# A change to a kernel

A Trainium2 kernel in raw Bass. Each change is traced through the code before it is run; then its result is given, and at the end why.

## The kernel

This version passes the check below. Parts that the changes do not touch are left out, as marked.

~~~python
from contextlib import ExitStack
import numpy as np
import concourse.bass as bass
from concourse import mybir
P = 128
# ... lines 6 to 11 stand in the diff
G4 = 4
GN = G4 * P
HEADS = 4
BIG = 1.0e30
START = -1.0e29
EPS = 1e-5
SLOPE = 0.2
HALF = P // 2
# ... lines 20 to 25 stand in the diff
AX = mybir.AxisListType
ENG = mybir.EngineType
ds = bass.ds
def padded(n_nodes, n_edges):
    nodes = -(-(n_nodes + CW) // GN) * GN
    tiles = -(-n_edges // (P * 2 * C)) * 2 * C
    return nodes, tiles
class Names:
    pass
class Chain:
    def __init__(self, eng, sem, before=0):
        self.eng, self.sem, self.before, self.n = eng, sem, before, 0
    def add(self, ins):
        ins.then_inc(self.sem, 1)
        self.n += 1
        return ins
    def wait(self):
        self.eng.wait_ge(self.sem, self.before + self.n)
    def step(self, ins):
        self.add(ins)
        self.wait()
# ... lines 47 to 51 left out
def new_semaphore(nc, m, name):
    semaphore = nc.alloc_semaphore(name)
    m.semaphores.append(semaphore)
    return semaphore
# ... lines 56 to 59 left out
def make_constants(pool, m, chain, ready):
    ch = Chain(pool, chain)
# ... lines 62 to 64 left out
    ch.step(pool.affine_select(out=m.ident[:], in_=m.ident[:], compare_op=ALU.not_equal, fill=1.0,
                               base=0, pattern=[[-1, P]], channel_multiplier=1))
# ... lines 67 to 69 left out
def setup_phase(nc, k, m, early):
    T, NP, N = k.T, k.NP, k.N
    with ExitStack() as ctx:
        sb = lambda n, s, d: ctx.enter_context(nc.sbuf_tensor(n, s, d))
        sem = lambda n: new_semaphore(nc, m, n)
# ... lines 75 to 83 left out
        loaded = sem("su_loaded")
        lo_ready = sem("su_lo_ready")
        chain = sem("su_chain")
# ... lines 87 to 100 left out
            def _(pool):
                pool.wait_ge(early.idx_loaded, 16)
                gather_straight(pool, k, m, early, k.table[0], 0, IN_SETUP)
# ... lines 104 to 148 left out
    return next(n for n, (first, last) in enumerate(slabs(k)) if first <= g < last)
def load_x(sp, k, m, x_from, x_loaded):
    for n, (first, last) in enumerate(slabs(k)):
        cols = slice(first * G4, last * G4)
        sp.dma_start(m.x[:, cols, :], x_from.rearrange("(n p) d -> p n d", p=P)[:, cols, :]).then_inc(x_loaded[n], 16)
def add_bias(pool, k, m, bias, x_loaded, biased):
    for n, (first, last) in enumerate(slabs(k)):
# ... lines 156 to 159 left out
def norm_phase(nc, k, m, name, table=None, x_from=None, x_to=None, early=None):
    NB, NG = k.NB, k.NG
    with ExitStack() as ctx:
        sb = lambda n, s, d: ctx.enter_context(nc.sbuf_tensor(name + n, s, d))
        sem = lambda n: new_semaphore(nc, m, name + n)
# ... lines 165 to 170 left out
        chain, var_ready, std_ready, shift_ready = sem("chain"), sem("var_ready"), sem("std_ready"), sem("shift_ready")
# ... lines 172 to 200 left out
                def _(pool):
                    make_constants(pool, m, constants_chain, constants)
# ... lines 203 to 255 left out
def attention_tables_phase(nc, k, m, ad, early):
    NG, NB = k.NG, k.NB
    with ExitStack() as ctx:
        sb = lambda n, s, d: ctx.enter_context(nc.sbuf_tensor("at_" + n, s, d))
        sem = lambda n: new_semaphore(nc, m, "at_" + n)
        ps = lambda n: ctx.enter_context(nc.psum_tensor("at_" + n, [P, 512], F32))
# ... lines 262 to 268 left out
        loaded, w_ready, rep_ready, rows_ready = sem("loaded"), sem("w_ready"), sem("rep_ready"), sem("rows_ready")
        copied, moved, chain, turned_ready = sem("copied"), sem("moved"), sem("chain"), sem("turned_ready")
# ... lines 271 to 282 left out
            def _(pool):
                gather_straight(pool, k, m, early, k.table[0], IN_SETUP, IN_TABLES)
# ... lines 285 to 299 left out
            def _(act):
                for g in range(NG):
                    act.wait_ge(spread_ready, g + 1)
                    act.activation(ad[:, g * GN:(g + 1) * GN], d_ps[g % 2][:], ACT.Copy).then_inc(spread, 1)
# ... lines 304 to 321 left out
def lookup_phase(nc, k, m, s_el, early):
    NB, T = k.NB, k.T
    L = 2 * C
    PER = 512 // C
    with ExitStack() as ctx:
        sb = lambda n, s, d: ctx.enter_context(nc.sbuf_tensor("lu_" + n, s, d))
        sem = lambda n: new_semaphore(nc, m, "lu_" + n)
        place = [sb(f"place{r}", [P, L * P], BF16) for r in range(4)]
        onehot = [sb(f"onehot{b}", [P, L * P], BF16) for b in range(2)]
# ... lines 331 to 340 left out
            def _(sp):
                for t, d in ((m.dst_here, "dst_el"), (m.dst_beside[:, 0, :], "dst_before"), (m.dst_beside[:, 1, :], "dst_after")):
                    sp.dma_start(t[:] if d == "dst_el" else t, k.dram[d]).then_inc(early.dst_loaded, 16)
                def load(at):
                    sp.wait_ge(place_free, at.n + 1)
                    sp.dma_start(place[at.r][:], place_rows[:, ds(at.n * (L * P), L * P)]).then_inc(place_ready[at.r], 16)
                skewed(sp, steps, Item, [(0, load)])
# ... lines 348 to 361 left out
                def make(at):
                    v.wait_ge(place_ready[at.r], 16 * (at.turn + 1))
                    v.wait_ge(block_ready, at.n + 1)
                    v.tensor_scalar(onehot[at.b][:], place[at.r][:], m.part_f[:], None, ALU.is_equal).then_inc(onehot_ready, 1)
# ... lines 366 to 388 left out
def segment_max_phase(nc, k, m, s_el, early):
    T = k.T
    TB, TAIL = T // P, T % P
    with ExitStack() as ctx:
        sb = lambda n, s, d: ctx.enter_context(nc.sbuf_tensor("sg_" + n, s, d))
        sem = lambda n: new_semaphore(nc, m, "sg_" + n)
# ... lines 395 to 402 left out
        rows = [sb(f"rows{n}", [P, TB + 1, P], F32) for n in range(3)]
        line_ps = ctx.enter_context(nc.psum_tensor("sg_line_ps", [P, 512], F32))
        t_ps = [[ctx.enter_context(nc.psum_tensor(f"sg_t_ps{n}_{half}", [P, 512], F32)) for half in range(2)] for n in range(3)]
        chain, cols_ready, lines_ready = sem("chain"), sem("cols_ready"), sem("lines_ready")
# ... lines 407 to 426 left out
            def _(pool):
                gather_straight(pool, k, m, early, k.table[0], IN_SETUP + IN_TABLES + T // (2 * C), IN_MAXIMA)
# ... lines 429 to 447 left out
            def _(act):
                for n in range(3):
                    act.wait_ge(turned, 2 * n + 2)
                    act.activation(m.tl[:, n, GN:T], t_ps[n][1][:, 0:T - GN], ACT.Copy).then_inc(taken, 1)
# ... lines 452 to 486 left out
    def __init__(self, k, w, i, j, ring=RING):
        turn = i + j // ring
        self.w, self.r, self.b = w, j % ring, j % 2
        self.chunk = turn * ring + self.r
# ... lines 491 to 495 left out
def steps(eng, k, w, count, body, ring=RING):
# ... lines 497 to 501 left out
        body(lambda d, j=j: At(k, w, full, j + d, ring))
class Item:
    def __init__(self, turn, j):
        self.turn = turn + j // 4
        self.n, self.r, self.b = turn * 4 + j, j % 4, j % 2
# ... lines 507 to 520 left out
def over_chunks(eng, k, wide, body, ring=RING):
    if not wide:
        steps(eng, k, None, k.NC, lambda at: body(at(0)), ring)
    else:
        with eng.Fori(0, k.NW) as w:
            steps(eng, k, w, k.NC, lambda at: body(at(0)))
def over_chunks_lagged(eng, k, wide, first, second, per_window=None, ring=RING):
# ... lines 528 to 540 left out
def both_paths(eng, m, path):
    narrow = eng.value_load(m.narrow_i[:], min_val=0, max_val=1)
    with eng.If(narrow != 0):
        path(False)
    with eng.Else():
        path(True)
def bases_of(eng, nc, k, table, chunk, w, most=None):
    if w is not None:
        return [w * CW] * C
    _, values = nc.values_load_multi_w_load_instructions(
        table[0:1, ds(chunk * C, C)], engines=(eng.engine,), min_val=0, max_val=k.N - 1 if most is None else most,
        skip_runtime_bounds_check_because="setup_phase bounds the bases, and takes this path only where the others fit")
    return values
# ... lines 554 to 559 left out
def clear_bank(pe, m, bank, cols):
    pe.matmul(bank[:, 0:cols], m.zeros[:], m.zeros[:].unsqueeze(1).to_broadcast([1, cols // P, P]), start=True, stop=False)
def gather_chunk(pool, rows, idx, arrived, table):
    for t in range(C):
        pool.indirect_dma_start(rows[:, t, :], None, table, bass.IndirectOffsetOnAxis(ap=idx[:, t:t + 1], axis=0)
                                ).then_inc(arrived, 16)
# ... lines 566 to 570 left out
    early = Names()
    early.gathered = [nc.alloc_semaphore(f"{name}gathered{r}") for r in range(RING)]
    early.idx_ready = nc.alloc_semaphore(name + "idx_ready")
    early.idx_seen = nc.alloc_semaphore(name + "idx_seen")
    early.all = early.gathered + [early.idx_ready, early.idx_seen]
    return early
def early_rows(nc, name, rows, begun):
    early = Names()
    early.rows, early.begun = rows, begun
    early.gathered = [nc.alloc_semaphore(f"{name}gathered{r}") for r in range(len(rows))]
    early.idx_loaded, early.dst_loaded = nc.alloc_semaphore(name + "idx_loaded"), nc.alloc_semaphore(name + "dst_loaded")
    early.all = early.gathered + [early.idx_loaded, early.dst_loaded]
# ... lines 583 to 601 left out
        idx = m.idx[0][:, at.r * C:(at.r + 1) * C]
# ... lines 603 to 610 left out
    first = 0 if s.early is None else 1
    idx_ready = s.idx_ready if s.early is None else s.early.idx_ready
# ... lines 613 to 624 left out
    loops = max(0, (k.NC // RING - 1 - first) // 2)
# ... lines 626 to 647 left out
    loops = max(0, (turns - 3) // 2)
# ... lines 649 to 653 left out
def gather_program(pool, k, m, s, table, wide):
    (gather_by_window if wide else gather_in_order)(pool, k, m, s, table)
def arrived(s, at):
    return (s.gathered if at.w is None else s.gathered_w)[at.r]
def edge_resources(nc, m, ctx, name, onehots=2, early=None, onehot_width=CW):
    sb = lambda n, s, d: ctx.enter_context(nc.sbuf_tensor(name + n, s, d))
    sem = lambda n: new_semaphore(nc, m, name + n)
    s = Names()
    s.early = early
    s.rows = m.rows if onehot_width == CW else early.rows
    s.onehot_wide = None
    s.onehot = [sb(f"onehot{b}", [P, C * onehot_width], F32) for b in range(onehots)]
    s.rows_free = [sem(f"rows_free{b}") for b in range(len(s.rows))]
    s.gathered = [sem(f"gathered{b}") for b in range(RING)] if early is None else early.gathered
    s.gathered_w = s.gathered if early is None else [sem(f"gathered_w{b}") for b in range(RING)]
    s.idx_ready, s.idx_seen = sem("idx_ready"), sem("idx_seen")
    s.agg_ready, s.agg_free, s.added = sem("agg_ready"), sem("agg_free"), sem("added")
    s.chain = sem("chain")
    return s, sb, sem
def onehot_view(s, wide, b):
    W = CW if wide else W_NARROW
    if wide and s.onehot_wide is not None:
        return s.onehot_wide[b].rearrange("p (t w) -> p t w", w=W)
    at = s.onehot[b] if len(s.onehot) == 2 else s.onehot[0]
    first = b * C * W if len(s.onehot) == 1 and not wide else 0
    return at[:, first:first + C * W].rearrange("p (t w) -> p t w", w=W)
def onehot_of(v, m, s, chunk, w, b):
    W = W_NARROW if w is None else CW
    view = onehot_view(s, w is not None, b)
    nodes = (m.iota_f if w is None else m.iota_w)[:, 0:W]
# ... lines 684 to 686 left out
def next_window(v, m, chain, w):
    v.tensor_scalar(m.iota_w[:], m.iota_w[:], float(CW), None, ALU.add).then_inc(chain, 1)
    v.wait_ge(chain, w + 1)
def attention_edges(nc, k, m, acc, ad, early):
    STEPS = C + 7
    with ExitStack() as ctx:
        s, sb, sem = edge_resources(nc, m, ctx, "e0_", early=early, onehot_width=W_NARROW)
        wide_part = lambda first, count: m.more[:, first * C * CW:(first + count) * C * CW]
        s.onehot_wide = [wide_part(b, 1) for b in range(2)]
# ... lines 696 to 702 left out
        agg = [ctx.enter_context(nc.psum_tensor(f"e0_agg{n}", [P, 512], F32)) for n in range(2)]
        diff_ready, p_ready, weights_ready = sem("diff_ready"), sem("p_ready"), sem("weights_ready")
        windows, cleared = sem("windows"), sem("cleared")
        s.idx = [sb(f"idx{b}", [P, len(s.rows) * C], I32) for b in range(2)]
        with nc.Block() as block:
            @block.gpsimd
            def _(pool):
                gather_straight(pool, k, m, early, k.table[0], early.begun, len(s.rows) * C)
                both_paths(pool, m, lambda wide: gather_by_window(pool, k, m, s, k.table[0]) if wide
                           else gather_long_ring(pool, k, m, s, k.table[0]))
            @block.scalar
            def _(act):
                def p_of(at):
                    n, chunk, w, b = at.n, at.chunk, at.w, at.b
                    act.wait_ge(diff_ready, n + 1)
                    act.activation(pl[b][:, :, 0], diff[:], ACT.Exp).then_inc(p_ready, 1)
                clear_by_scalar(act, m, acc[:, 1, :]).then_inc(cleared, 1)
                both_paths(act, m, lambda wide: over_chunks(act, k, wide, p_of, RING if wide else len(s.rows)))
            @block.vector
            def _(v):
# ... lines 723 to 727 left out
                def path(wide):
                    W = CW if wide else W_NARROW
# ... lines 730 to 733 left out
                    def weigh(at):
                        n, chunk, w, b = at.n, at.chunk, at.w, at.b
                        ch = Chain(v, s.chain, n * STEPS)
                        onehot, ins = onehot_of(v, m, s, chunk, w, b)
# ... lines 738 to 756 left out
                    def add(at):
                        cols = ds(chunk_window(v, k, m, at), CW)
                        v.wait_ge(s.agg_ready, at.n + 1)
                        for n, (window, part) in enumerate(((acc[:, 0, cols], slice(0, P)), (acc[0:HALF, 1, cols], slice(0, HALF)),
                                                            (acc[HALF:P, 1, cols], slice(HALF, P)))):
                            v.tensor_tensor(window, window, agg[at.b][part, n * CW:(n + 1) * CW], ALU.add).then_inc(s.added, 1)
                        v.wait_ge(s.added, 3 * at.n + 3)
                        v.sem_inc(s.agg_free, 1)
                        v.sem_inc(s.rows_free[at.r], 1)
# ... lines 766 to 768 left out
            def _(pe):
                def path(wide):
                    W = CW if wide else W_NARROW
                    weights = weights_of[wide]
                    def sums(at):
                        rel = tile_windows(pe, nc, k, m, at)
                        pe.wait_ge(s.agg_free, at.n + 1)
# ... lines 776 to 779 left out
                        both = weights[at.b].rearrange("p (t a w) -> p t a w", a=2, w=W)
                        for t in range(C):
                            cols = ds(rel[t], W)
                            pe.matmul(to[:, 0, cols], s.rows[at.r][:, t, :], both[:, t, 0, :], start=False, stop=False)
                            ins = pe.matmul(to[:, 1:3, cols], m.ones[:], both[:, t, :, :], start=False, stop=(t == C - 1))
                        ins.then_inc(s.agg_ready, 1)
                    over_chunks(pe, k, wide, sums, RING if wide else len(s.rows))
                both_paths(pe, m, path)
# ... lines 788 to 811 stand in the diff
                        window = acc[:, ds(chunk_window(v, k, m, at), CW)]
                        v.wait_ge(s.agg_ready, at.n + 1)
                        v.tensor_tensor(window, window, agg[at.b][:, 0:CW], ALU.add).then_inc(s.added, 1)
# ... lines 815 to 826 stand in the diff
                        clear_bank(pe, m, agg[at.b], CW)
# ... lines 828 to 838 stand in the diff
    with ExitStack() as ctx:
        s, sb, sem = edge_resources(nc, m, ctx, "e2_")
        two = lambda n: [sb(f"{n}{b}", [P, E], F32) for b in range(2)]
        w1, w2, b1 = sb("w1", [P, P], F32), sb("w2", [P, P], F32), sb("b1", [P, 1], F32)
        b2, b2_part, b2_sum = sb("b2", [3, P], F32), sb("b2_part", [3, P], BF16), sb("b2_sum", [3, P], F32)
        b2_parts, ones_b = sb("b2_parts", [3, G4, P], BF16), sb("ones_b", [3, P], BF16)
        edge, low1, low2, filt1, message = two("edge"), two("low1_"), two("low2_"), two("filt1_"), two("message")
# ... lines 846 to 849 left out
        agg = [ctx.enter_context(nc.psum_tensor(f"e2_agg{n}", [P, 512], F32)) for n in range(2)]
        consts, start, windows = sem("consts"), sem("start"), sem("windows")
# ... lines 852 to 856 left out
        def walk(eng, wide, slots, per_window=None):
# ... lines 858 to 864 left out
        with nc.Block() as block:
            @block.sync
            def _(sp):
# ... lines 868 to 870 left out
                def load(at):
                    sp.wait_ge(z1_ready, at.n + 1)
                    sp.dma_start(edge[at.b][:], k.dram["edge_T"][:, ds(at.chunk * E, E)]).then_inc(edge_ready[at.b], 16)
# ... lines 874 to 876 left out
            def _(pool):
                both_paths(pool, m, lambda wide: gather_program(pool, k, m, s, k.table[2], wide))
            @block.tensor
            def _(pe):
# ... lines 881 to 885 left out
                def path(wide):
                    W = CW if wide else W_NARROW
                    def first_product(at):
                        pe.wait_ge(edge_ready[at.b], 16 * (at.pair + 1))
                        pe.wait_ge(z1_free, at.n + 1)
                        for half in range(2):
                            cols = slice(half * 512, (half + 1) * 512)
                            ins = pe.matmul(z1[:, cols], w1[:], edge[at.b][:, cols], start=True, stop=True)
                        ins.then_inc(z1_ready, 1)
                    def second_product(at):
# ... lines 896 to 900 left out
                        for t in range(C):
                            cols = slice(t * P, (t + 1) * P)
                            ins = pe.matmul(z2[at.b][:, cols], filt1[at.b][:, cols], w2[:], start=False, stop=(t % G4 == G4 - 1))
                        ins.then_inc(z2_ready, 1)
                    def sums(at):
                        rel = tile_windows(pe, nc, k, m, at)
# ... lines 907 to 975 left out
                    def make(at):
                        onehot_of(v, m, s, at.chunk, at.w, at.b)[1].then_inc(onehot_ready, 1)
                    def add(at):
                        window = acc[:, ds(chunk_window(v, k, m, at), CW)]
                        v.wait_ge(s.agg_ready, at.n + 1)
                        v.tensor_tensor(window, window, agg[at.b][:, 0:CW], ALU.add).then_inc(s.added, 1)
                        v.wait_ge(s.added, at.n + 1)
                        v.sem_inc(s.agg_free, 1)
# ... lines 984 to 989 left out
        s, sb, sem = edge_resources(nc, m, ctx, "e1_", onehots=1, early=early)
        ps = lambda n: ctx.enter_context(nc.psum_tensor("e1_" + n, [P, 512], F32))
        key = [sb(f"key{b}", [P, HEADS, CW], F32) for b in range(2)]
# ... lines 993 to 1006 left out
        agg = [ps(f"agg{n}") for n in range(2)]
# ... lines 1008 to 1013 left out
        start, windows, cleared, row_cleared = sem("start"), sem("windows"), sem("cleared"), sem("row_cleared")
# ... lines 1015 to 1025 left out
            def _(sp):
                def load(at):
                    n, chunk, w, b = at.n, at.chunk, at.w, at.b
                    sp.wait_ge(key_free, n + 1)
                    sp.dma_start(key[b][:], k.dram["key_dram"][:, :, ds(chunk_window(sp, k, m, at), CW)]).then_inc(key_ready[b], 16)
                both_paths(sp, m, lambda wide: over_chunks(sp, k, wide, load))
            @block.gpsimd
            def _(pool):
                pool.memset(shift_row[:], START).then_inc(row_cleared, 1)
                both_paths(pool, m, lambda wide: gather_program(pool, k, m, s, k.table[1], wide))
# ... lines 1036 to 1104 left out
                    def begin(at):
                        turn_rows(at)
                        products(at, windows_of(at))
# ... lines 1108 to 1244 left out
    def __init__(self, nc, ctx, k, m, name):
        self.nc, self.ctx, self.k, self.m, self.name = nc, ctx, k, m, name
    def sb(self, n, shape, dt=F32):
        return self.ctx.enter_context(self.nc.sbuf_tensor(self.name + n, shape, dt))
    def ps(self, n):
        return self.ctx.enter_context(self.nc.psum_tensor(self.name + n, [P, 512], F32))
    def sem(self, n):
        return new_semaphore(self.nc, self.m, self.name + n)
# ... lines 1253 to 1256 left out
def attention_output(nc, k, m, acc, ad):
    NB, NG = k.NB, k.NG
    STEPS = 11
    LINES = 4
# ... lines 1261 to 1285 left out
            def _(pool):
                pool.wait_ge(loaded, 48)
                add_bias(pool, k, m, bias, x_loaded, biased)
# ... lines 1289 to 1307 left out
            def _(act):
                act.wait_ge(shifted, 1)
                act.activation(e[:], e[:], ACT.Exp).then_inc(factors, 1)
# ... lines 1311 to 1367 left out
            def _(pool):
                first_turn(pool, k, m, early, k.table[1])
# ... lines 1370 to 1394 left out
            def _(act):
                for g in range(k.NG):
                    if g >= OUTS:
                        act.wait_ge(stored[g % OUTS], 16 * (g // OUTS))
                    for h in range(2, HEADS):
                        act.wait_ge(key_ready, HEADS * g + h + 1)
                        act.activation(out[g % OUTS][:, h, :], key_ps[(g * HEADS + h) % BANKS][:], ACT.Copy).then_inc(taken_high, 1)
# ... lines 1402 to 1421 left out
            def _(act):
                act.wait_ge(top_ready, 1)
                for n in range(PARTS):
                    row = shift_row[:, edges[n] * P:edges[n + 1] * P]
                    act.activation(row, row, ACT.Exp, bias=negative[:]).then_inc(row_ready, 1)
# ... lines 1427 to 1436 left out
def softmax_output(nc, k, m, acc, factor):
    F = HEADS * P
    NG = k.NG
# ... lines 1440 to 1464 left out
            def _(sp):
                for t, d in parts:
                    sp.dma_start(t, d).then_inc(loaded, 16)
                load_x(sp, k, m, k.dram["x_dram"], x_loaded)
                sp.wait_ge(loaded, 16 * len(parts))
            @block.gpsimd
            def _(pool):
                pool.wait_ge(setup, 3)
                add_bias(pool, k, m, bo, x_loaded, biased)
# ... lines 1474 to 1638 left out
            def _(act):
                act.sem_inc(y_ready, 1)
                with act.Fori(0, k.NG) as g:
                    act.wait_ge(y_ready, g + 1)
                    act.activation(h_T[:], m.hT[:, ds(g * GN, GN)], ACT.Copy).then_inc(copied, 1)
# ... lines 1644 to 1663 left out
def filter_output(nc, k, m, acc):
    NG = k.NG
    with ExitStack() as ctx:
# ... lines 1667 to 1675 left out
        with nc.Block() as block:
            @block.sync
            def _(sp):
                for t, d in ((w1, k.dram["Wf1T"]), (w2, k.dram["Wf2T"]), (b1, k.dram["b_fc1"].unsqueeze(1)), (bias, k.dram["b_fc2"].partition_broadcast(P))):
                    sp.dma_start(t[:], d).then_inc(loaded, 16)
                load_x(sp, k, m, k.dram["x_dram"], x_loaded)
                sp.wait_ge(loaded, 64)
            @block.gpsimd
            def _(pool):
                pool.wait_ge(loaded, 64)
                add_bias(pool, k, m, bias, x_loaded, biased)
            @block.tensor
            def _(pe):
                pe.wait_ge(loaded, 64)
                def first(g):
# ... lines 1691 to 1694 left out
                def second(g):
# ... lines 1696 to 1708 left out
            def _(act):
                act.preload_act_table_set("natural_log_exp_and_others")
                act.wait_ge(loaded, 64)
                for g in range(NG):
                    t = low[g % 2]
                    act.wait_ge(z_ready, g + 1)
                    if g >= 2:
                        act.wait_ge(mid_ready, g - 1)
                    act.activation(t[:], z_ps[g % 2][:], ACT.Abs, bias=b1[:]).then_inc(abs_ready, 1)
# ... lines 1718 to 1722 left out
            def _(v):
                v.wait_ge(loaded, 64)
                def larger(g):
                    v.wait_ge(abs_ready, g + 1)
                    v.tensor_scalar(top[g % 2][:], z_ps[g % 2][:], b1[:], 0.0, ALU.add, ALU.max).then_inc(top_ready, 1)
                def middle(g):
                    v.wait_ge(low_ready, g + 1)
                    v.wait_ge(top_ready, g + 1)
                    if g >= 2:
                        v.wait_ge(y_ready, g - 1)
                    v.scalar_tensor_tensor(mid[g % 2][:], low[g % 2][:], -LOG2, top[g % 2][:], ALU.add, ALU.add).then_inc(mid_ready, 1)
                def to_x(g):
                    v.wait_ge(y_ready, g + 1)
# ... lines 1736 to 1739 left out
                for g in range(NG):
                    middle(g)
                    if g + 1 < NG:
                        v.wait_ge(mid_ready, g)
                        larger(g + 1)
                    if g >= 1:
# ... lines 1746 to 1759 stand in the diff
            def _(sp):
                for t, d in ((w1, k.dram["W1"]), (w2, k.dram["W2"]), (b1, k.dram["b1"]), (bias, k.dram["b2"].partition_broadcast(P))):
                    sp.dma_start(t[:], d).then_inc(loaded, 16)
                sp.wait_ge(loaded, 64)
                def keep(at):
                    sp.wait_ge(y_free, at.n + 3)
                    sp.dma_start(x_to.rearrange("(n p) d -> p n d", p=P)[:, ds(at.n * G4, G4), :],
                                 m.x[:, ds(at.n * G4, G4), :]).then_inc(kept, 16)
                skewed(sp, k.NG, Item, [(0, keep)])
                sp.wait_ge(kept, 16 * k.NG)
            @block.tensor
            def _(pe):
# ... lines 1772 to 1781 stand in the diff
                    pe.wait_ge(mid_ready, 2 * at.n + 6)
                    for q in range(G4):
                        cols = slice(q * P, (q + 1) * P)
                        for half in range(2):
                            ins = pe.matmul(y_ps[at.b][:, cols], mid[at.b][:, half, cols], w2[:, half, :],
                                            start=(half == 0), stop=(half == 1))
                    ins.then_inc(y_ready, 1)
                skewed(pe, k.NG, Item, [(1, first), (0, second)])
            @block.scalar
            def _(act):
                act.wait_ge(loaded, 64)
                act.sem_inc(y_ready, 2)
                def relu(at):
                    act.wait_ge(y_ready, at.n + 1)
                    for half in range(2):
                        act.wait_ge(z_ready, 2 * at.n + half + 1)
                        act.activation(mid[at.b][:, half, :], z_ps[at.b][half][:], ACT.Relu, bias=b1[:, half:half + 1]
                                       ).then_inc(mid_ready, 1)
                skewed(act, k.NG, Item, [(0, relu)])
            @block.vector
# ... lines 1802 to 1817 stand in the diff
    m.semaphores = []
    def sbuf(ctx, name, shape, dt=F32):
        return ctx.enter_context(nc.sbuf_tensor("m_" + name, shape, dt))
    def nodes(ctx, layer):
        m.x = sbuf(ctx, f"x_{layer}", [P, k.NB, P])
    with ExitStack() as whole:
        m.src_idx = sbuf(whole, "src_idx", [P, k.T], I32)
        m.place_f = sbuf(whole, "place_f", [P, k.T])
# ... lines 1826 to 1838 left out
        with ExitStack() as layer:
# ... lines 1840 to 1862 left out
            acc = sbuf(layer, "acc0", [P, 2, k.NP])
# ... lines 1864 to 1871 left out
        with ExitStack() as layer:
            acc = sbuf(layer, "acc1", [P, HEADS, k.NP])
# ... lines 1874 to 1880 left out
            with ExitStack() as ctx:
                nodes(ctx, 2)
                softmax_output(nc, k, m, acc, factor)
                norm_phase(nc, k, m, "n2_", x_to=k.dram["x_dram"])
            product_phase(nc, k, m)
        clear_semaphores(nc, m)
        nodes(whole, 3)
        with ExitStack() as layer:
            acc = sbuf(layer, "acc2", [P, k.NP])
            filter_edges(nc, k, m, acc)
# ... lines 1891 to 1900 stand in the diff
    from concourse.bass_utils import run_bass_kernel_spmd
    a = {name: np.asarray(value) for name, value in inputs.items()}
    N, E = a["x"].shape[0], a["src"].shape[0]
    NP, T = padded(N, E)
    EP = T * P
    x = np.zeros((NP, P), np.float32)
    x[:N] = a["x"]
# ... lines 1908 to 1945 left out
    k.table = [nc.dram_tensor(f"table{n}", (NP, P), F32).ap() for n in range(4)]
# ... lines 1947 to 1949 left out
~~~

## The check

Each version is built for the chip and then run in the instruction-level simulator with its race detector on. The run must end, and the outputs must be finite and agree with the reference within bounds. A version can fail by a data race, a semaphore race, a deadlock, NaN or inf, wrong values, a read of memory that it has not written, or a refusal by the build. The simulator fills memory that was never written with NaN and refuses most reads of bytes that still belong to an earlier tile. The race detector takes semaphore waits and drains, with what follows from them, as order. Queue order serves between TensorE's matmuls and transposes, except in the row-tile case below; on another engine it does not order a compute instruction's write after an earlier compute instruction's read, whatever the distance. It also counts as data races, when nothing orders them, two engines on one PSUM bank and 32-partition quadrant, reads included; two matmuls from different row tiles of one tiling mode into one bank and quadrant; and two Pool instructions in which different Q7 cores both read or both write the same 16 partitions, the cores being counted from each operand's start partition. A wait on an engine's compute instruction covers its earlier compute instructions. Most reads of SBUF or PSUM bytes last written under another tensor's name are refused, padding included.

## Change 1, to the kernel above

~~~diff
--- before.py
+++ after.py
@@ -6,6 +6,7 @@
 C = 8
 RING = 4
 RING0 = 16
+ROUND, GATHERED = 5, 3
 IN_SETUP, IN_TABLES, IN_MAXIMA = 14, 30, 20
 W_NARROW = 16
 CW = 128
@@ -20,6 +21,7 @@
 LOG2 = float(np.log(2.0))
 F32 = mybir.dt.float32
 BF16 = mybir.dt.bfloat16
+F16 = mybir.dt.float16
 I32 = mybir.dt.int32
 ALU = mybir.AluOpType
 ACT = mybir.ActivationFunctionType
@@ -788,24 +790,153 @@
 def reset_windows(v, m, chain):
     v.tensor_copy(m.iota_w[:], m.iota_f[:]).then_inc(chain, 1)
     v.wait_ge(chain, 1)
-def sum_edges(nc, k, m, name, acc, table):
+class Round:
+    def __init__(self, number, half, static):
+        self.n, self.b, self.half, self.static = number, number % 2 if static else None, half, static
+def rounds_of(k):
+    count = k.NC // ROUND
+    return count, k.NC - count * ROUND
+def over_rounds(eng, k, body):
+    count, rest = rounds_of(k)
+    assert count >= 4 and rest <= GATHERED
+    loops = (count - 2) // 2
+    for n in range(2):
+        body(Round(n, 0, True))
+    with eng.Fori(0, loops) as i:
+        for b in range(2):
+            at = Round(i * 2 + 2 + b, i + 1, False)
+            at.b = b
+            body(at)
+    for n in range(2 + 2 * loops, count):
+        body(Round(n, n // 2, True))
+def mixed_sum_edges(nc, k, m, name, table):
+    NB, NC = k.NB, k.NC
+    COLS = NB * W_NARROW
+    PART = COLS // 2
+    L = 2 * C
+    HOTS = 4
+    GATHER = GATHERED
+    rounds, rest = rounds_of(k)
+    slab = [NB * n // 4 for n in range(5)]
+    shares = [NB * 3 * n // (L - 1) for n in range(L)]
     with ExitStack() as ctx:
-        s, sb, sem = edge_resources(nc, m, ctx, name)
-        agg = [ctx.enter_context(nc.psum_tensor(f"{name}agg{n}", [P, 512], F32)) for n in range(2)]
+        sb = lambda n, s, d: ctx.enter_context(nc.sbuf_tensor(name + n, s, d))
+        sem = lambda n: new_semaphore(nc, m, name + n)
+        ps = lambda n, s: ctx.enter_context(nc.psum_tensor(name + n, s, F32))
+        s = Names()
+        acc = m.hT
+        s.early, s.onehot_wide = None, None
+        more = [sb(f"rows{n}", [P, C, P], F32) for n in range(2 * GATHER - RING)]
+        s.rows = m.rows
+        slots = m.rows + more
+        counts = [sb(f"counts{b}", [P, NB, L * W_NARROW], BF16) for b in range(2)]
+        nodes = sb("nodes", [P, 3, NB, P], BF16)
+        whole = counts[1][:].rearrange("p n w -> p (n w)").bitcast(F32).rearrange("p (n d) -> p n d", d=P)
+        low, key = sb("low", [P, k.T], F32), sb("key", [P, k.T], F32)
+        whole_no = counts[0][:].rearrange("p n w -> p (n w)").bitcast(I32)[:, 0:k.T]
+        valid = counts[0][:].rearrange("p n w -> p (n w)").bitcast(F32)[:, k.T:2 * k.T]
+        number = sb("number", [P, COLS], F16)
+        number_i = counts[1][:].rearrange("p n w -> p (n w)").bitcast(I32)[:, 0:COLS]
+        number_b = sb("number_b", [P, P], BF16)
+        low_hot = [sb(f"low_hot{n}", [P, P], BF16) for n in range(HOTS)]
+        key_hot = [sb(f"key_hot{n}", [P, COLS], BF16) for n in range(HOTS)]
+        place_hot = [sb(f"place_hot{n}", [P, C * W_NARROW], F32) for n in range(2)]
+        s.onehot = [counts[b][:].rearrange("p n w -> p (n w)").bitcast(F32)[:, 0:C * CW] for b in range(2)]
+        idx = [sb(f"idx{b}", [P, GATHER * C], I32) for b in range(2)]
+        agg = [ps(f"agg{n}", [P, 512]) for n in range(2)]
+        out_ps = [ps(f"out{n}", [P, 512]) for n in range(2)]
+        count_ps = [ps(f"count{n}", [P, 2, 512]) for n in range(2)]
+        s.rows_free = [sem(f"rows_free{b}") for b in range(len(slots))]
+        s.gathered = [sem(f"gathered{b}") for b in range(len(slots))]
+        s.gathered_w = s.gathered
+        s.idx_ready, s.idx_seen = sem("idx_ready"), sem("idx_seen")
+        s.agg_ready, s.agg_free, s.added = sem("agg_ready"), sem("agg_free"), sem("added")
         onehot_ready, start, windows = sem("onehot_ready"), sem("start"), sem("windows")
+        number_ready, whole_loaded, keys = sem("number_ready"), sem("whole_loaded"), sem("keys")
+        hot_ready, counted, count_free, products = sem("hot_ready"), sem("counted"), sem("count_free"), sem("products")
+        placed_ready, window_added, part_ready, part_left = sem("placed_ready"), sem("window_added"), sem("part_ready"), sem("part_left")
         with nc.Block() as block:
+            @block.sync
+            def _(sp):
+                sp.wait_ge(number_ready, 2)
+                sp.dma_start(whole, table.rearrange("(n p) d -> p n d", p=P)).then_inc(whole_loaded, 16)
+                sp.wait_ge(whole_loaded, 16)
             @block.gpsimd
             def _(pool):
-                both_paths(pool, m, lambda wide: gather_program(pool, k, m, s, table, wide))
+                pool.iota(number_i, [[1, COLS]], base=0, channel_multiplier=0).then_inc(number_ready, 1)
+                def gather_round(at):
+                    for j in range(GATHER):
+                        r = GATHER * at.b + j
+                        pool.wait_ge(s.rows_free[r], at.half + 1)
+                        pool.sem_inc(s.idx_seen, 1)
+                        if at.static and at.n < 2:
+                            first = (at.n * ROUND + j) * C
+                            gather_chunk(pool, slots[r], m.src_idx[:, first:first + C], s.gathered[r], table)
+                        else:
+                            if j == 0:
+                                pool.wait_ge(s.idx_ready, at.n - 1)
+                                pool.sem_inc(s.idx_seen, 1)
+                            gather_chunk(pool, slots[r], idx[at.b][:, j * C:(j + 1) * C], s.gathered[r], table)
+                def copy_next(at, count):
+                    b = 1 - at.b
+                    if not (at.static and at.n < 3):
+                        for j in range(GATHER):
+                            pool.wait_ge(s.gathered[GATHER * b + j], (at.half + b) * (16 * C))
+                            pool.sem_inc(s.idx_seen, 1)
+                    pool.tensor_copy(idx[b][:, 0:count * C], m.src_idx[:, ds((at.n + 1) * (ROUND * C), count * C)]).then_inc(s.idx_ready, 1)
+                def narrow():
+                    def body(at):
+                        gather_round(at)
+                        if not (at.static and at.n == 0):
+                            last = at.static and at.n == rounds - 1
+                            copy_next(at, rest if last else GATHER)
+                    over_rounds(pool, k, body)
+                    b, half = rounds % 2, rounds // 2
+                    pool.wait_ge(s.idx_ready, rounds - 1)
+                    pool.sem_inc(s.idx_seen, 1)
+                    for j in range(rest):
+                        r = GATHER * b + j
+                        pool.wait_ge(s.rows_free[r], half + 1)
+                        pool.sem_inc(s.idx_seen, 1)
+                        gather_chunk(pool, slots[r], idx[b][:, j * C:(j + 1) * C], s.gathered[r], table)
+                both_paths(pool, m, lambda wide: gather_by_window(pool, k, m, s, table) if wide else narrow())
+            @block.scalar
+            def _(act):
+                def narrow():
+                    act.wait_ge(whole_loaded, 16)
+                    def split(n):
+                        part, q = n // 4, n % 4
+                        if part:
+                            act.wait_ge(part_left, n - 3)
+                        rows = slice(slab[q], slab[q + 1])
+                        act.activation(nodes[:, part, rows, :].rearrange("p n d -> p (n d)"),
+                                       whole[:, rows, :].rearrange("p n d -> p (n d)"), ACT.Copy).then_inc(part_ready, 1)
+                    def body(at):
+                        first = at.static and at.n == 0
+                        if at.static and at.n == 1:
+                            act.wait_ge(part_left, 12)
+                        if not (at.static and at.n < 2):
+                            act.wait_ge(products, at.n - 1)
+                        for t in range(L):
+                            if first and t < 12:
+                                split(t)
+                            act.wait_ge(counted, at.n * L + t + 3)
+                            act.activation(counts[at.b][:, :, t * W_NARROW:(t + 1) * W_NARROW].rearrange("p (h n) w -> p h n w", h=2),
+                                           count_ps[t % 2][:, :, 0:PART].rearrange("p h (n w) -> p h n w", w=W_NARROW),
+                                           ACT.Copy).then_inc(count_free, 1)
+                    over_rounds(act, k, body)
+                both_paths(act, m, lambda wide: None if wide else narrow())
             @block.vector
             def _(v):
                 for free in s.rows_free:
                     v.sem_inc(free, 1)
+                v.sem_inc(s.agg_free, 2)
                 reset_windows(v, m, start)
-                v.memset(acc[:], 0.0).then_inc(start, 1)
-                v.wait_ge(start, 2)
-                v.sem_inc(s.agg_free, 2)
-                def path(wide):
+                v.wait_ge(number_ready, 1)
+                v.tensor_copy(number[:], number_i).then_inc(number_ready, 1)
+                v.tensor_copy(number_b[:], m.iota_f[:]).then_inc(keys, 1)
+                v.wait_ge(number_ready, 2)
+                def wide_path():
                     def make(at):
                         onehot_of(v, m, s, at.chunk, at.w, at.b)[1].then_inc(onehot_ready, 1)
                     def add(at):
@@ -815,12 +946,91 @@
                         v.wait_ge(s.added, at.n + 1)
                         v.sem_inc(s.agg_free, 1)
                         v.sem_inc(s.rows_free[at.r], 1)
-                    over_chunks_lagged(v, k, wide, make, add, lambda w: next_window(v, m, windows, w))
-                both_paths(v, m, path)
+                    v.wait_ge(whole_loaded, 16)
+                    over_chunks_lagged(v, k, True, make, add, lambda w: next_window(v, m, windows, w))
+                def narrow():
+                    ch = Chain(v, keys, 1)
+                    ch.step(v.tensor_scalar(whole_no, m.src_idx[:], P - 1, None, ALU.bitwise_and))
+                    ch.step(v.tensor_copy(low[:], whole_no))
+                    ch.step(v.tensor_scalar(whole_no, m.src_idx[:], 7, None, ALU.logical_shift_right))
+                    ch.step(v.tensor_copy(key[:], whole_no))
+                    ch.step(v.scalar_tensor_tensor(key[:], key[:], float(W_NARROW), m.place_f[:], ALU.mult, ALU.add))
+                    ch.step(v.tensor_scalar(valid, m.place_f[:], float(W_NARROW), None, ALU.is_lt))
+                    ch.step(v.scalar_tensor_tensor(key[:], key[:], 1.0, valid, ALU.add, ALU.mult))
+                    ch.step(v.tensor_scalar(key[:], key[:], -1.0, None, ALU.add))
+                    def leave(n):
+                        part, q = n // 4, n % 4
+                        v.wait_ge(part_ready, n + 1)
+                        rows = slice(slab[q], slab[q + 1])
+                        v.tensor_tensor(whole[:, rows, :], whole[:, rows, :], nodes[:, part, rows, :], ALU.subtract).then_inc(part_left, 1)
+                    def hots(at, t):
+                        tile = at.n * (ROUND * C) + GATHER * C + t
+                        v.wait_ge(counted, at.n * L + t + 1 if not (at.static and at.n * L + t < 2) else 1)
+                        q = t % HOTS
+                        v.tensor_scalar(low_hot[q][:], number_b[:], low[:, ds(tile, 1)], None, ALU.is_equal).then_inc(hot_ready, 1)
+                        v.tensor_scalar(key_hot[q][:], number[:], key[:, ds(tile, 1)], None, ALU.is_equal).then_inc(hot_ready, 1)
+                    def make(n, b, j):
+                        chunk = n * ROUND + j
+                        v.tensor_tensor(place_hot[b][:].rearrange("p (t w) -> p t w", w=W_NARROW),
+                                        m.iota_f[:, 0:W_NARROW].unsqueeze(1).to_broadcast([P, C, W_NARROW]),
+                                        m.place_f[:, ds(chunk * C, C)].unsqueeze(2).to_broadcast([P, C, W_NARROW]),
+                                        ALU.is_equal).then_inc(placed_ready, 1)
+                    def add(n, b, parity, j):
+                        g = n * GATHER + j
+                        base = v.value_load(m.base_i[0:1, ds((n * ROUND + j) * C, 1)], min_val=0, max_val=k.N - 1)
+                        window = acc[:, ds(base, CW)]
+                        v.wait_ge(s.agg_ready, g + 1)
+                        v.tensor_tensor(window, window, agg[parity][:, 0:CW], ALU.add).then_inc(s.added, 1)
+                        v.wait_ge(s.added, g + 1)
+                        v.sem_inc(s.agg_free, 1)
+                        v.sem_inc(s.rows_free[GATHER * b + j], 1)
+                    def windows_of(n, b, half):
+                        chunk = n * ROUND + GATHER + half
+                        v.wait_ge(products, n + 1)
+                        for t, base in enumerate(bases_of(v, nc, k, m.base_i, chunk, None)):
+                            window = acc[:, ds(base, W_NARROW)]
+                            count = n * L + half * C + t
+                            cols = slice((half * C + t) * W_NARROW, (half * C + t + 1) * W_NARROW)
+                            v.wait_ge(window_added, count + L + L)
+                            v.tensor_tensor(window, window, out_ps[b][:, cols], ALU.add).then_inc(window_added, 1)
+                    def body(at):
+                        n, b = at.n, at.b
+                        second = at.static and n == 0
+                        third = at.static and n < 2
+                        for t in range(L):
+                            if t == 1:
+                                make(n, b, 0)
+                            if t == 4 and not second:
+                                add(n - 1, 1 - b, 1 - b, 2)
+                            if t in (5, 12) and not third:
+                                windows_of(n - 2, b, 0 if t == 5 else 1)
+                            if t == 6:
+                                make(n, 1 - b, 1)
+                            if t == 9:
+                                add(n, b, b, 0)
+                            if t == 11:
+                                make(n, b, 2)
+                            if t == 14:
+                                add(n, b, 1 - b, 1)
+                            hots(at, t)
+                            if second and 2 <= t < 14:
+                                leave(t - 2)
+                    v.sem_inc(window_added, 2 * L)
+                    over_rounds(v, k, body)
+                    b = rounds % 2
+                    add(rounds - 1, 1 - b, 1 - b, 2)
+                    for half in range(2):
+                        windows_of(rounds - 2, b, half)
+                    for j in range(rest):
+                        make(rounds, (b + j) % 2, j)
+                        add(rounds, b, (b + j) % 2, j)
+                    for half in range(2):
+                        windows_of(rounds - 1, 1 - b, half)
+                    v.wait_ge(window_added, (rounds + 2) * L)
+                both_paths(v, m, lambda wide: wide_path() if wide else narrow())
             @block.tensor
             def _(pe):
-                def path(wide):
-                    W = CW if wide else W_NARROW
+                def wide_path():
                     def sums(at):
                         rel = tile_windows(pe, nc, k, m, at)
                         pe.wait_ge(s.agg_free, at.n + 1)
@@ -828,11 +1038,65 @@
                         pe.wait_ge(arrived(s, at), (at.turn + 1) * 16 * C)
                         pe.wait_ge(onehot_ready, at.n + 1)
                         for t in range(C):
-                            ins = pe.matmul(agg[at.b][:, ds(rel[t], W)], s.rows[at.r][:, t, :],
-                                            s.onehot[at.b][:, t * W:(t + 1) * W], start=False, stop=(t == C - 1))
+                            ins = pe.matmul(agg[at.b][:, ds(rel[t], CW)], s.rows[at.r][:, t, :],
+                                            s.onehot[at.b][:, t * CW:(t + 1) * CW], start=False, stop=(t == C - 1))
                         ins.then_inc(s.agg_ready, 1)
-                    over_chunks(pe, k, wide, sums)
-                both_paths(pe, m, path)
+                    over_chunks(pe, k, True, sums)
+                def narrow():
+                    def sums(n, half, b, j):
+                        g, parity, r = n * GATHER + j, (b + j) % 2, GATHER * b + j
+                        rel = bases_of(pe, nc, k, m.rel_i, n * ROUND + j, None, CW - W_NARROW)
+                        pe.wait_ge(s.agg_free, g + 1)
+                        clear_bank(pe, m, agg[parity], CW)
+                        pe.wait_ge(s.gathered[r], (half + 1) * (16 * C))
+                        pe.wait_ge(placed_ready, g + 1)
+                        for t in range(C):
+                            ins = pe.matmul(agg[parity][:, ds(rel[t], W_NARROW)], slots[r][:, t, :],
+                                            place_hot[parity][:, t * W_NARROW:(t + 1) * W_NARROW], start=False, stop=(t == C - 1))
+                        ins.then_inc(s.agg_ready, 1)
+                    def build(at, t):
+                        q, count = t % HOTS, at.n * L + t
+                        pe.wait_ge(hot_ready, 2 * count + 2)
+                        pe.wait_ge(count_free, count + 1)
+                        for half in range(2):
+                            ins = pe.matmul(count_ps[t % 2][:, half, 0:PART], low_hot[q][:], key_hot[q][:, half * PART:(half + 1) * PART],
+                                            start=True, stop=True)
+                        ins.then_inc(counted, 1)
+                    def multiply(n, b, first, last):
+                        for i in range(first, last):
+                            part, block_no = i // NB, i % NB
+                            ins = pe.matmul(out_ps[b][:, 0:L * W_NARROW], nodes[:, part, block_no, :], counts[b][:, block_no, :],
+                                            start=(i == 0), stop=(i == 3 * NB - 1))
+                        if last == 3 * NB:
+                            ins.then_inc(products, 1)
+                    def begin(n, b):
+                        pe.wait_ge(count_free, (n + 1) * L + 2)
+                        pe.wait_ge(window_added, n * L + L)
+                    def body(at):
+                        n, b = at.n, at.b
+                        start_up = at.static and n == 0
+                        if at.static and n == 1:
+                            pe.wait_ge(part_ready, 12)
+                        for t in range(L):
+                            build(at, t)
+                            if t == 0 and not start_up:
+                                sums(n - 1, at.half - 1 + b, 1 - b, 2)
+                            if t == 1 and not start_up:
+                                begin(n - 1, 1 - b)
+                            if t >= 1 and not start_up:
+                                multiply(n - 1, 1 - b, shares[t - 1], shares[t])
+                            if t in (5, 10):
+                                sums(n, at.half, b, 0 if t == 5 else 1)
+                    pe.sem_inc(counted, 2)
+                    pe.sem_inc(count_free, 2)
+                    over_rounds(pe, k, body)
+                    b, half = rounds % 2, rounds // 2
+                    sums(rounds - 1, (rounds - 1) // 2, 1 - b, 2)
+                    begin(rounds - 1, 1 - b)
+                    multiply(rounds - 1, 1 - b, 0, 3 * NB)
+                    for j in range(rest):
+                        sums(rounds, half, b, j)
+                both_paths(pe, m, lambda wide: wide_path() if wide else narrow())
 def filter_edges(nc, k, m, acc):
     E = C * P
     SETUP = 15
@@ -1746,14 +2010,14 @@
                         to_x(g - 1)
                 to_x(NG - 1)
                 v.wait_ge(y_taken, NG)
-def perceptron_output(nc, k, m, acc, x_to):
+def perceptron_output(nc, k, m, x_to):
     with ExitStack() as ctx:
         a = Node(nc, ctx, k, m, "o3_")
         w1, w2, b1, bias = a.sb("w1", [P, 2 * P]), a.sb("w2", [P, 2, P]), a.sb("b1", [P, 2]), a.sb("bias", [P, P])
         mid = [a.sb(f"mid{b}", [P, 2, GN]) for b in range(2)]
         z_ps, y_ps = [[a.ps(f"z{b}_{half}") for half in range(2)] for b in range(2)], [a.ps(f"y{b}") for b in range(2)]
-        loaded, sum_ready, z_ready, mid_ready, chain, y_ready, y_free = (
-            a.sem(n) for n in ("loaded", "sum_ready", "z_ready", "mid_ready", "chain", "y_ready", "y_free"))
+        loaded, z_ready, mid_ready, chain, y_ready, y_free = (
+            a.sem(n) for n in ("loaded", "z_ready", "mid_ready", "chain", "y_ready", "y_free"))
         kept = a.sem("kept")
         with nc.Block() as block:
             @block.sync
@@ -1772,10 +2036,9 @@
                 pe.wait_ge(loaded, 64)
                 pe.sem_inc(mid_ready, 4)
                 def first(at):
-                    pe.wait_ge(sum_ready, at.n + 1)
                     pe.wait_ge(mid_ready, 2 * at.n + 2)
                     for half in range(2):
-                        pe.matmul(z_ps[at.b][half][:], w1[:, half * P:(half + 1) * P], acc[:, ds(at.n * GN, GN)],
+                        pe.matmul(z_ps[at.b][half][:], w1[:, half * P:(half + 1) * P], m.hT[:, ds(at.n * GN, GN)],
                                   start=True, stop=True).then_inc(z_ready, 1)
                 def second(at):
                     pe.wait_ge(y_free, at.n + 1)
@@ -1802,16 +2065,13 @@
             def _(v):
                 v.wait_ge(loaded, 64)
                 v.sem_inc(y_free, 2)
-                def join(at):
-                    cols = ds(at.n * GN, GN)
-                    v.tensor_tensor(acc[:, cols], acc[:, cols], m.hT[:, cols], ALU.add).then_inc(sum_ready, 1)
                 def to_x(at):
                     ch = Chain(v, chain, at.n * 2)
                     v.wait_ge(y_ready, at.n + 3)
                     add_to_x(v, m, at.n, y_ps[at.b], bias, ch)
                     ch.close(2)
                     v.sem_inc(y_free, 1)
-                skewed(v, k.NG, Item, [(1, join), (-1, to_x)])
+                skewed(v, k.NG, Item, [(-1, to_x)])
 def build(nc, k):
     k.NC, k.NB, k.NG, k.NW = k.T // C, k.NP // P, k.NP // GN, k.NP // CW
     m = Names()
@@ -1891,10 +2151,8 @@
             filter_output(nc, k, m, acc)
             norm_phase(nc, k, m, "n3_", k.table[3])
         clear_semaphores(nc, m)
-        with ExitStack() as layer:
-            acc = sbuf(layer, "acc3", [P, k.NP])
-            sum_edges(nc, k, m, "e3_", acc, k.table[3])
-            perceptron_output(nc, k, m, acc, k.dram["out"])
+        mixed_sum_edges(nc, k, m, "e3_", k.table[3])
+        perceptron_output(nc, k, m, k.dram["out"])
         clear_semaphores(nc, m)
 def kernel(**inputs):
     from concourse import bacc
~~~

### Trace

**Step 1. The hunks in order.**
- Constants: `ROUND, GATHERED = 5, 3` and `F16` are added.
- `sum_edges` becomes `mixed_sum_edges`. Of every five chunks, three are gathered (six slots, `agg`). Two are done by counts: `low_hot`, `key_hot`, `count_ps`, `counts`, `nodes`, `out_ps`.
- `acc` is now `m.hT`. SP loads `whole` over `counts[1]`. Pool, ScalarE, VectorE and PE programs are new, with about fifteen semaphores.
- The wide path keeps its old form, with `s.onehot` inside `counts`.
- `perceptron_output` loses `acc`, `sum_ready` and `join`, and reads `m.hT`.
- `build` drops `acc3`.

**Step 2. Algebra.** `low` is src & 127 and `key` is (src >> 7)·16 + place, or -1 where place is 16 or more. `low_hot.T @ key_hot` gives counts[low, block·16 + place]. `nodes` is loaded with node = n·128 + p, so `nodes[:, part, block_no, :]` as stationary against `counts[b][:, block_no, :]` gives [d, 256]. The three bf16 parts sum to nearly fp32. Column numbers stay below 1024, exact in fp16. Adding into `m.hT` replaces `join`.

**Step 3. PSUM and shapes.** `agg` 2 + `out_ps` 2 + `count_ps` 2×2 = 8 banks. Each half of `count_ps` is one bank, and PART must be at most 512, so NB at most 64. NB is a multiple of 4, so both halves hold whole 16-column blocks. All matmul outputs are fp32. SBUF: the layer's `acc3` and the old one-hots go. `counts`, `nodes` and the rest cost about 103 KB at an assumed NB of 44. The exact total cannot be formed, but the earlier layer held a four-times-NP accumulator.

**Step 4. Aliases in `counts`.** Pool iota writes `number_i` in `counts[1]`. VectorE waits `number_ready` 1, copies, increments to 2, and SP waits 2 before the DMA. `whole_no` and `valid` sit in `counts[0]`. Every step there is waited on `keys`, starting from 1. ScalarE's first copy into `counts[0]` waits `counted` 3, so build 0, so `hot_ready` 2, which is issued after those steps. `counts[1]` is first overwritten in round 1 after `part_left` 12. Ordered.

**Step 5. Splitting.** `split(4)` waits `part_left` 1, which is `leave(0)`. `leave(4)` waits `part_ready` 5. VectorE runs `leave(t-2)` at t = 2..13 and ScalarE runs `split(t)` at t = 0..11. `leave(0)` at t=2 needs only `split(0)`, so nothing circles. PE waits `part_ready` 12 in round 1 before reading `nodes`.

**Step 6. Counting pipeline.** `counted` and `count_free` start at 2. Build c waits `count_free` c+1, so copy c-2 is done. Copy c waits `counted` c+3, so build c is done. Hots c waits c+1, so build c-2 is done, while the ring of four needs only c-4. In round n ScalarE waits `products` n-1, so `multiply(n-2)` has finished with `counts[b]`. PE finishes that at t=15 of round n-1 without needing round n copies. `begin(n-1)` waits `count_free` nL+2, all copies of round n-1. No cycle appears.

**Step 7. `out_ps`.** `begin(n)` waits `window_added` (n+1)L. With 2L preset, this means windows through round n-2 are added, the earlier user of that bank. `windows_of(n-2)` waits `products` n-1. The tail keeps the same numbers: `begin(rounds-1)` needs rounds·L, met in the body.

**Step 8. Gathered part.** With g = 3n+j, parity (b+j)%2 equals g%2. Sums g waits `agg_free` g+1, so add g-2 is done. `make(n,·,0)` at t=1 reuses parity b, last used by (n-1,1), added at t=14. `make(·,1)` at t=6 follows the add at t=4. `make(·,2)` at t=11 follows the add at t=9. Slots 3b+j wait `rows_free` half+1 and `gathered` (half+1)·128. For the third sum of round n-1, half-1+b is right for both parities.

**Step 9. Index copies.** Copy in round n makes `idx_ready` n, and round n+1 waits n. Reuse of `idx[1-b]` waits for round n-1's gathers: (half+b)·128, with half rounds of that parity if n is even and half+1 if odd. The last round copies `rest` chunks only if it is static, so only for an odd count. For an even count it copies 24 columns at rounds·40, and with rest below 3 that leaves `src_idx`. The inputs' sizes are not printed. T = 784 (assumed, about 100000 edges) gives NC = 98, 19 rounds, rest 3: static and in bounds. This remains conditional on the unseen size.

**Step 10. Same-engine order on `m.hT`.** Does every `add` follow the last window addition? At t=9, `agg_ready` comes from PE after build 5, which waited for hots 5, issued after the t=5 windows. At t=4 build (n,0) does it; in the tail, build 15 of the last round does it for the first add and `placed_ready` for the others. At t=14 the sums ran after build 10, hots 13 waits only for build 11, and the windows were issued at t=12. The sixteenth addition is therefore not ordered before this add. Do the bytes meet? The addition belongs to the last tile of chunk 5n-6, 16 columns. The add starts at the base of chunk 5n+1. Six whole chunks, 6144 destination-ordered edges, lie between. At a mean degree near 20 that is some 300 nodes, well beyond 16 columns, so the accesses should not overlap. Destination order is inferred from the window design.

**Step 11. Operand legality.** `low[:, ds(tile, 1)]` is a [P,1] fp32 pointer scalar at a register offset. The printed earlier scalars are static, and the Trainium skill does not say whether the builder accepts this. Bitwise and shift on int32 run in raw-bit mode (the Trainium skill, DVE scalar operands page). `base_i` read per tile agrees with `bases_of`, whose default maximum is N-1, and NP is at least N+CW. ScalarE reads PSUM and writes bf16 only to SBUF.

**Step 12. Table rows and perceptron.** All NP rows of `table[3]` are now read and multiplied by zero counts. NaN in a padded row would spread. The norm phase's writing loop is left out. Its `NG` suggests all groups, and padded x starts at zero. In `perceptron_output` only `(-1, to_x)` remains; `skewed` is left out. PE's waits on `sum_ready` went with its increments. `m.hT` is complete at the end of the Block, since VectorE waits `window_added` (rounds+2)L.

**Step 13. Weighing.** No certain fault was found. The riskiest new access is the t=14 add on `m.hT` beside unfinished window additions, kept apart by `chunk = n * ROUND + GATHER + half` against round n-2's bases. Behind it come the register-offset scalar, the last index copy and padded table rows. The forecast is a pass, with a data race the leading alternative.

Verdict before the run: it passes the check (chance of passing: 70 in 100).

### Result

The version deadlocked.

~~~text
DeadlockException: Deadlock detected!
simulate(): machine quiescent with 6 timeline(s) still parked — deadlock:
  Core 0: PL waits for an instruction of its own.
  The program has branches, so an instruction said to be still to come may never run.
  Core 0: PL is stuck at I-24090 (EventSemaphore, just after kernel.py:566): e3_gathered3 (Sem103) is 128 and must be >= 256. PL I-24112 (DMACopy, kernel.py:566) would add 16, but comes 9 instructions after this wait, on the same engine; 23 more instructions would add to it.
  Core 0: ACT is stuck at I-24845 (Activation, kernel.py:924): e3_counted (Sem118) is 56 and must be >= 57. PE I-27516 (Matmult, kernel.py:1062) adds 1 on each pass of its loop, and PE is stuck in that loop at I-28279; 47 more instructions would add to it.
  Core 0: PE is stuck at I-28279 (EventSemaphore, just before kernel.py:1054): e3_gathered3 (Sem103) is 128 and must be >= 256. PL I-24112 (DMACopy, kernel.py:566) would add 16, but comes 9 instructions after I-24090, where PL is stuck; 23 more instructions would add to it.
  Core 0: DVE is stuck at I-31580 (FusedRegOps, just before kernel.py:970): e3_counted (Sem118) is 56 and must be >= 57. PE I-27516 (Matmult, kernel.py:1062) adds 1 on each pass of its loop, and PE is stuck in that loop at I-28279; 47 more instructions would add to it.
  ... the rest is left out
~~~

## Trying a fix

Pool is parked in its own program: `e3_gathered3` is 128 and must be >= 256. Slot 3 is `GATHER * b + j` with b = 1, j = 0, so the wait is in `copy_next` of an even round. The threshold `(at.half + b) * (16 * C)` gives 256 at half 1, which is round 2. Only round 1 has filled slot 3 by then, for 128; the next 128 come from round 3, behind this wait. PE then waits for the same 256 in `sums` of round 3 after 54 builds: 2 + 54 is the `counted` value 56 that holds ACT and DVE. Step 9 read `b` as the round's parity, but `b = 1 - at.b` reverses it. Before the copy, the opposite slots have been filled half times in an even round and half + 1 in an odd one. The threshold needs `at.half + at.b`. As written it is also one filling short in odd rounds, leaving index reads unordered before the copy. The message's end is cut. The printed waits in `sums` and `gather_round` count correctly.

~~~diff
--- before.py
+++ after.py
@@ -882,5 +882,5 @@
                     if not (at.static and at.n < 3):
                         for j in range(GATHER):
-                            pool.wait_ge(s.gathered[GATHER * b + j], (at.half + b) * (16 * C))
+                            pool.wait_ge(s.gathered[GATHER * b + j], (at.half + at.b) * (16 * C))
                             pool.sem_inc(s.idx_seen, 1)
                     pool.tensor_copy(idx[b][:, 0:count * C], m.src_idx[:, ds((at.n + 1) * (ROUND * C), count * C)]).then_inc(s.idx_ready, 1)
~~~

Round 2 now waits for 128 and round 3 for 256 on slots 0 to 2, both already issued, so Pool never waits for its own later gathers, and each copy follows the reads of the index buffer it replaces. No space or semaphore changes. The first deadlock came in round 3, so later faults may have been hidden: the last index copy if the round count is even, the addition to `m.hT` at t = 14, or padded table rows. A pass is likelier than not. Chance of passing: 80 in 100.

The patched version passed the check.

The pass confirms that the corrected threshold ends the deadlock and that no second fault shows at these inputs; it does not prove other round counts, and the patched version was not run on a chip. The patch cures the fault, adds no needless order and gives up no part of the change. One forecast phrase is false: "The first deadlock came in round 3". Pool stopped in round 2; PE stopped in round 3.

## Why change 1 failed

An engine cannot pass a wait that only its own later instruction satisfies. The rule comes from the code and the message. A chip would hang too, since the debugging-hangs page of the Trainium skill names unsatisfiable semaphore waits as a cause. Before the change, `sum_edges` gathered through the shared `gather_program`, so `copy_next` and its threshold did not exist.

The trace in hindsight. Step 9 failed. It quotes the wait as "(half+b)·128, with half rounds of that parity if n is even and half+1 if odd". The second half correctly states what has been gathered, but the expression gives the reverse. The step put no number in; round 2, the first that `if not (at.static and at.n < 3)` does not exempt, would have shown the fault.

The step then turned to the last copy and its bounds, and no step tested the Pool queue for a wait on its own later gather. Step 13 carried the error on by finding no certain fault.

The possible overlap named in steps 10 and 13 rests on an order of additions that the patched version keeps, and its run reported no race there.

To carry over. When a loop waits on a semaphore that earlier instructions of its own queue raise, with a count computed from the round or its parity, put in the first unexempted even and odd rounds and compare each count with the increments issued before the wait on that queue. A larger count hangs if only that queue raises the semaphore; a smaller one may leave the latest reads of the buffer unordered.
